# Opening quad of the attention phase split into two halves, with its loads, normalisation, transposes and semaphore counts rearranged

A Trainium2 kernel in raw Bass, reviewed for correctness before it was run.

## The reference

~~~python
import numpy as np
import jax
import jax.numpy as jnp
def _softmax(x, axis=-1):
    return jax.nn.softmax(x, axis=axis)
def _gelu(x):
    return jax.nn.gelu(x, approximate=True)
def _silu(x):
    return jax.nn.silu(x)
def _sigmoid(x):
    return jax.nn.sigmoid(x)
def _layernorm(x, axis=-1, eps=1e-05):
    m = jnp.mean(x, axis=axis, keepdims=True)
    v = jnp.var(x, axis=axis, keepdims=True)
    return (x - m) / jnp.sqrt(v + eps)
def _scatter_add(tgt, idx, src, axis=0):
    return tgt.at[idx].add(src)
def _segment_sum(src, seg, n):
    return jax.ops.segment_sum(src, seg, n)
kernel_name = 'mk_macaron_d1_jaxref_r4_37a46c'
def setup_inputs(seed: int=0):
    np.random.seed(seed)
    _w = jnp.asarray
    def _L0_attn_setup():
        import jax, jax.numpy as jnp
        import numpy as np
        H = 16
        def _split_heads(t):
            B, N, D = t.shape
            return t.reshape(B, N, H, D // H).transpose(0, 2, 1, 3)
        key = jax.random.key(seed)
        ks = jax.random.split(key, 9)
        B, N, D = (4, 1024, 256)
        mk = lambda k, shape: jax.random.normal(k, shape, dtype=jnp.float32) * 0.02
        return {'x': jax.random.normal(ks[0], (B, N, D), dtype=jnp.float32), 'Wq': mk(ks[1], (D, D)), 'bq': mk(ks[2], (D,)), 'Wk': mk(ks[3], (D, D)), 'bk': mk(ks[4], (D,)), 'Wv': mk(ks[5], (D, D)), 'bv': mk(ks[6], (D,)), 'Wo': mk(ks[7], (D, D)), 'bo': mk(ks[8], (D,))}
    _L0_attn_in = _L0_attn_setup()
    def _L0_ffn_setup():
        import jax, jax.numpy as jnp
        import numpy as np
        E = 8
        K = 2
        CF = 1.25
        key = jax.random.key(seed)
        kx, kr, kg, ku, kd = jax.random.split(key, 5)
        D, F = (256, 1024)
        x = jax.random.normal(kx, (4, 512, D), dtype=jnp.float32)
        router_w = 0.02 * jax.random.normal(kr, (E, D), dtype=jnp.float32)
        wg = jax.random.normal(kg, (E, D, F), dtype=jnp.float32) / np.sqrt(D)
        wu = jax.random.normal(ku, (E, D, F), dtype=jnp.float32) / np.sqrt(D)
        wd = jax.random.normal(kd, (E, F, D), dtype=jnp.float32) / np.sqrt(F)
        return {'x': x, 'router_w': router_w, 'wg': wg, 'wu': wu, 'wd': wd}
    _L0_ffn_in = _L0_ffn_setup()
    _d = {'L0_attn_x': _L0_attn_in['x'], 'L0_attn_Wq': _L0_attn_in['Wq'], 'L0_attn_bq': _L0_attn_in['bq'], 'L0_attn_Wk': _L0_attn_in['Wk'], 'L0_attn_bk': _L0_attn_in['bk'], 'L0_attn_Wv': _L0_attn_in['Wv'], 'L0_attn_bv': _L0_attn_in['bv'], 'L0_attn_Wo': _L0_attn_in['Wo'], 'L0_attn_bo': _L0_attn_in['bo'], 'L0_ffn_router_w': _L0_ffn_in['router_w'], 'L0_ffn_wg': _L0_ffn_in['wg'], 'L0_ffn_wu': _L0_ffn_in['wu'], 'L0_ffn_wd': _L0_ffn_in['wd']}
    _x0 = _d['L0_attn_x']
    _d['L0_attn_x'] = jax.random.normal(jax.random.fold_in(jax.random.key(seed), 1), (4, 2048, 256), dtype=_x0.dtype)
    del _x0
    return _d
def reference(L0_attn_x, L0_attn_Wq, L0_attn_bq, L0_attn_Wk, L0_attn_bk, L0_attn_Wv, L0_attn_bv, L0_attn_Wo, L0_attn_bo, L0_ffn_router_w, L0_ffn_wg, L0_ffn_wu, L0_ffn_wd):
    def _L0_attn_ref(x, Wq, bq, Wk, bk, Wv, bv, Wo, bo):
        import jax, jax.numpy as jnp
        import numpy as np
        H = 16
        def _split_heads(t):
            B, N, D = t.shape
            return t.reshape(B, N, H, D // H).transpose(0, 2, 1, 3)
        B, N, D = x.shape
        d_head = D // H
        s = (d_head ** 0.5) ** (-0.25)
        q = _split_heads(x @ Wq + bq)
        _ = x @ Wk + bk
        v = _split_heads(x @ Wv + bv)
        q = jax.nn.softmax(q, axis=-1) * s
        k = jax.nn.softmax(q, axis=-2) * s
        ctx = jnp.einsum('bhnd,bhne->bhde', k, v)
        attn = jnp.einsum('bhnd,bhde->bhne', q, ctx)
        attn = attn.transpose(0, 2, 1, 3).reshape(B, N, D)
        return attn @ Wo + bo
    def _L0_ffn_ref(x, router_w, wg, wu, wd):
        import jax, jax.numpy as jnp
        import numpy as np
        E = 8
        K = 2
        CF = 1.25
        B, L, D = x.shape
        xf = x.reshape(-1, D)
        N = xf.shape[0]
        capacity = max(1, int(CF * N / E))
        logits = xf @ router_w.T
        probs = jax.nn.softmax(logits, axis=-1)
        topw, topi = jax.lax.top_k(probs, K)
        topw = topw / (topw.sum(-1, keepdims=True) + 1e-06)
        fe = topi.reshape(-1)
        fw = topw.reshape(-1)
        ft = jnp.repeat(jnp.arange(N), K)
        order = jnp.lexsort((-fw, fe))
        se, sw, st = (fe[order], fw[order], ft[order])
        counts = jax.ops.segment_sum(jnp.ones_like(se), se, num_segments=E)
        starts = jnp.cumsum(counts) - counts
        rank = jnp.arange(N * K) - starts[se]
        keep = rank < capacity
        pos = jnp.where(keep, rank, capacity)
        disp = jnp.zeros((E, capacity + 1, D), x.dtype).at[se, pos].set(xf[st])
        disp = disp[:, :capacity]
        g = jnp.einsum('ecd,edf->ecf', disp, wg)
        u = jnp.einsum('ecd,edf->ecf', disp, wu)
        eo = jnp.einsum('ecf,efd->ecd', jax.nn.silu(g) * u, wd)
        gathered = eo[se, jnp.minimum(pos, capacity - 1)]
        contrib = gathered * (sw * keep.astype(x.dtype))[:, None]
        out = jnp.zeros_like(xf).at[st].add(contrib)
        return out.reshape(B, L, D)
    x = L0_attn_x
    x = x + 0.5 * _L0_ffn_ref(_layernorm(x, axis=-1), L0_ffn_router_w, L0_ffn_wg, L0_ffn_wu, L0_ffn_wd)
    x = x + _L0_attn_ref(_layernorm(x, axis=-1), L0_attn_Wq, L0_attn_bq, L0_attn_Wk, L0_attn_bk, L0_attn_Wv, L0_attn_bv, L0_attn_Wo, L0_attn_bo)
    x = x + 0.5 * _L0_ffn_ref(_layernorm(x, axis=-1), L0_ffn_router_w, L0_ffn_wg, L0_ffn_wu, L0_ffn_wd)
    return x
_drawn_inputs = setup_inputs
def setup_inputs(seed=0):
    import zlib
    import numpy as np
    out = dict(_drawn_inputs(seed))
    spreads = {}
    factors = {'L0_attn_Wq': 26.057,
     'L0_attn_bq': 200.0,
     'L0_attn_Wv': 8.0,
     'L0_attn_bv': 5.917,
     'L0_attn_Wo': 6.276}
    for name, (base, spread) in spreads.items():
        noise = np.random.default_rng([zlib.crc32(name.encode()), seed]).standard_normal(out[name].shape)
        drawn = base * np.exp(spread * noise) if base else spread * noise
        out[name] = jnp.asarray(drawn.astype(out[name].dtype))
    for name, factor in factors.items():
        out[name] = (out[name] * factor).astype(out[name].dtype)
    return out
~~~

## The kernel before

This version passed the check below.

Parts that the change does not touch are left out, as marked.

~~~python
import concourse.bass as bass
from concourse import mybir
from contextlib import ExitStack
from collections import namedtuple
def macaron_block(nc, x, wq, bq, wv, bv, wo, bo, router_w, wg, wu, wd, out):
    f32, f16, b16, i32, u32, i16 = (mybir.dt.float32, mybir.dt.float16, mybir.dt.bfloat16,
                               mybir.dt.int32, mybir.dt.uint32, mybir.dt.int16)
    ALU, ACT, AX = mybir.AluOpType, mybir.ActivationFunctionType, mybir.AxisListType
    add, sub, mult = ALU.add, ALU.subtract, ALU.mult
    P = 128
    B, SEQ, D = x.shape
    N = B * SEQ
    E, _, F = wg.shape
    C = int(1.25 * N / E)
    NT = N // P
    KD = D // P
    FT = F // P
    H = 16
    DH = D // H
    HS = float((DH ** 0.5) ** -0.25)
    QTOP = 2.0 ** 14
    BT = SEQ // P
    QUADS = BT // 4
    ST = C // P
    CH = 4
    CW = C // CH
    HB = 4
    UNITS = FT * CH
    PARTS = ((0,), (1, 2), (3, 4), (5, 6, 7), (8, 9))
    NEEDED_BY = [s * P // CW for s in range(ST)]
    READ_TILL = [((s + 1) * P - 1) // CW for s in range(ST)]
    G4 = 4
    PAIR = 2 * G4
    RING = 4
    STEPS = NT // PAIR
    TC = NT // G4
    LT = 8
    LP = NT // LT
    EPS = 1e-5
    XSCALE = 2.0 ** 10
    WTOP = 13
    LOOP_STEPS = 56 - 6 * QUADS
    HSHIFT = 2.0 ** -39
    ROUNDS = 5
    RADIX = 8
    HALF_BITS = 15
    LOWS = 1 << HALF_BITS
    CUTS = RADIX - 1
    BY_DVE = 5
    NEVER = float(1 << 20)
    ONE = 1 << 23
    ROUND = 1.5 * 2.0 ** 23
    HALF = (P - 1) / 2
# ... lines 54 to 58 left out
    with ctx:
        def sb(name, shape, dt):
            return ctx.enter_context(nc.sbuf_tensor(name, shape, dt))
        def sem(name):
            return ctx.enter_context(nc.semaphore(name))
        bank = [ctx.enter_context(nc.psum_tensor(f"bank{i}", [P, 512], f32)) for i in range(8)]
        RW = D + E
        rows_d = nc.dram_tensor("rows_d", [N, RW], f32, kind="Internal").ap()
        x1_d = nc.dram_tensor("x1_d", [N, D], f32, kind="Internal").ap()
# ... lines 68 to 195 left out
        s_bootx = sem("boot_scale_steps")
        s_passed = sem("waits_passed")
        s_atw = sem("attention_loaded")
        def ffn_sems(p):
# ... lines 200 to 210 left out
        class Chain:
            def __init__(self, eng, sm):
                self.eng, self.sm, self.base, self.n = eng, sm, 0, 0
            def mark(self, ins):
                self.n += 1
                return ins.then_inc(self.sm, 1)
            def wait(self):
                self.eng.wait_ge(self.sm, self.base + self.n)
            def step(self, ins):
                self.mark(ins)
                self.wait()
            def enter(self, i, per):
                self.start, self.per = self.base + self.n, per
                self.base, self.n = self.start + i * per, 0
            def leave(self, trips):
                assert self.n == self.per, (self.n, self.per)
                self.base, self.n = self.start + trips * self.per, 0
        gathered = [sem(f"gathered{j}") for j in range(len(PARTS))]
        turned = [sem(f"rows_turned{c}") for c in range(CH)]
        sems = [ffn_sems("a"), ffn_sems("b")]
        at_names = ("x1_in stat rstd xn hi lo q cent ex qs qhi qlo ekhi eklo gt gt_out "
                    "out x2 ctx ctm a m_amax m_max m_scale m_hi m_lo dstep").split()
        at = namedtuple("AttentionSems", at_names)(*(sem(f"at_{n}") for n in at_names))
        x1_first = sem("at_x1_first")
        xt_in = [sem(f"at_rows_turned{r}") for r in range(2)]
        qt_in = [sem(f"at_queries_turned{r}") for r in range(2)]
        block = ctx.enter_context(nc.Block())
        bank16 = [b[:, :].bitcast(f16) for b in bank]
        rows_stored = [sem(f"rows_stored{j}") for j in range(RING)]
        def stored(S, j, n):
            return 16 * (n + (2 * STEPS // RING + (G4 if j == 0 else 0) if S.first else 0))
        def settle(eng):
            eng.sem_inc(s_passed, 1)
        def scales(ch, v, a, s, inv):
            ch.step(v.tensor_scalar_max(s, a, 2.0 ** -20))
            ch.step(v.tensor_scalar(s.bitcast(i32), s.bitcast(i32), 0x7F800000, None, ALU.bitwise_and))
            ch.step(v.tensor_scalar(s.bitcast(i32), s.bitcast(i32), -1.0, float((254 + WTOP) * ONE), mult, add))
# ... lines 248 to 264 left out
        def bc(ap, axis, n):
            ap = ap.unsqueeze(axis)
            shape = list(ap.shape)
            shape[axis] = n
            return ap.to_broadcast(shape)
        def col(ap, i, n=1):
            return ap[:, i:i + n] if isinstance(i, int) else ap[:, bass.ds(i, n)]
        def wait_for(eng, sm, n):
            if not (isinstance(n, int) and n <= 0):
                eng.wait_ge(sm, n)
        def tiles(ap, t, n):
            return ap[:, t:t + n] if isinstance(t, int) else ap[:, bass.ds(t, n)]
        def two_moments(v, r, pair, t):
            two = tiles(xs, t + 2 * pair, 2).rearrange("p t d -> p d t")
            return v.bn_stats(moments[:, r, 2 * pair:2 * pair + 2, :].rearrange("p g s -> p (g s)"), two)
        def variance_of(v, r):
            return v.tensor_scalar(rstd[:, r, :], moments[:, r, :, 2], XSCALE ** -2 / D, EPS * XSCALE ** -2, mult, add)
        def batches(eng, body):
            body(-1, range(QUADS))
            body(0, range(QUADS))
            with eng.Fori(0, B - 2) as i:
                body(i + 1, range(QUADS))
            body(B - 1, range(QUADS - 1))
        def quad(b, j):
            b, j = b + j // QUADS, j % QUADS
            return None if isinstance(b, int) and not 0 <= b < B else (b, j)
        def quads(b, j):
            s = j + 1
            return [quad(b, s + n) for n in (3, 2, 1, 0, -1, -1 - QUADS)]
        def nothing(n):
            pass
        def route_part(ap, h):
            return ap[:, 0:PAIR * FIRST] if h == 0 else ap[:, PAIR * FIRST:NT]
        def in_batches(b):
            return not isinstance(b, int) or 0 <= b < B
        at_rows = [rows[:, j] for j in range(RING)]
        at_xt = [xt2[:, :, :, :, :].rearrange("p h t c n -> p (h t) c n"),
                 wgu[1][:, :, :, :].rearrange("p a k f -> p (a k f)")[:, 0:G4 * 2 * D].rearrange(
                     "p (t c n) -> p t c n", t=G4, c=2 * KD)]
        def turned_by(q):
            b, j = q
            return 16 * (QUADS // 2 * b + j // 2 + 1)
        xt2_flat = xt2[:, :, :, :, :].rearrange("p h t c n -> p h (t c n)")
        FIRST = STEPS - 2
        TURN_BANK = (0, 3)
        SPLIT_FROM = 2
        AMAX_JOIN, AMAX_TURN, AMAX_TOP, AMAX_SPREAD = 25, 28, 30, 31
        AMAX_AT = {u: (k // 4, k % 4) for k, u in enumerate((7, 10, 13, *range(16, 25)))}
        PIECE_AT = {5 + i + i // 2: i for i in range(LP)}
        PE_PIECE_AT = {u + 2: i for u, i in PIECE_AT.items()}
        READ_AT = 20
        @block.gpsimd
        def _(pool):
            gs = Chain(pool, s_gstep)
            gs.mark(pool.memset(ident[:, :], 0.0))
# ... lines 320 to 355 left out
            def gather(S, n):
                pool.wait_ge(S.ids_ready, n + 1)
                settle(pool)
                for j, blocks in enumerate(PARTS):
                    for s in blocks:
                        pool.indirect_dma_start(
                            out=gat_w[:, s, :], out_offset=None, in_=rows_d,
                            in_offset=bass.IndirectOffsetOnAxis(ap=id_next[:, s:s + 1], axis=0),
                            bounds_check=N - 1).then_inc(gathered[j], 16)
            def expert(S, e, dst, last):
                if not last:
                    for i in range(LP):
# ... lines 368 to 377 left out
            def ffn(S, dst, head, beside):
                def power(q, r):
                    pool.wait_ge(S.stat_ready, q + 1)
                    pool.tensor_tensor(rstd[:, r, :], rstd[:, r, :], mhalf[:, :], ALU.pow).then_inc(S.rstd_ready, 1)
                def low(q, r):
                    pool.wait_ge(S.hi_ready, q + 1)
                    j = q % RING
                    pool.tensor_tensor(rows[:, j, :, D:2 * D], xn[:, r, :, :], rows[:, j, :, 0:D],
                                       sub).then_inc(S.lo_ready, 1)
                def step(i, beside):
                    power(2 * i + 1, 1)
# ... lines 389 to 400 left out
                low(2 * STEPS - 2, 0)
                low(2 * STEPS - 1, 1)
                for j in range(RING):
                    pool.wait_ge(rows_stored[j], stored(S, j, 2 * STEPS // RING + (G4 if j == 0 else 0)))
                gather(S, 0)
                pool.wait_ge(S.kept, 16 * (1 if S is sems[0] else B * QUADS))
                pool.sem_inc(S.landed, 1)
                with pool.Fori(0, E - 1) as e:
                    expert(S, e, dst, False)
                expert(S, E - 1, dst, True)
            def power(b, j):
                q, r = QUADS * b + j, j % 2
                pool.wait_ge(at.stat, q + 1)
                pool.tensor_tensor(rstd[:, r, :], rstd[:, r, :], mhalf[:, :], ALU.pow).then_inc(at.rstd, 1)
                pool.wait_ge(at.rstd, 2 * q + 1)
                pool.tensor_tensor(nmean[:, r, :], nmean[:, r, :], rstd[:, r, :], mult).then_inc(at.rstd, 1)
            def norm_low(b, j):
                pool.wait_ge(at.hi, QUADS * b + j + 1)
                pool.tensor_tensor(at_rows[j][:, :, D:2 * D], xn[:, j % 2, :, :], at_rows[j][:, :, 0:D],
                                   sub).then_inc(at.lo, 1)
            def queries_low(b, j):
                pool.wait_ge(at.qhi, QUADS * b + j + 1)
                pool.tensor_tensor(qrow[:, j % 2, :, D:2 * D], qb[:, j % 2], qrow[:, j % 2, :, 0:D],
                                   sub).then_inc(at.qlo, 1)
            def keys_low(b, j):
                pool.wait_ge(at.ekhi, QUADS * b + j + 1)
                pool.tensor_tensor(ekrow[:, j % 2, :, D:2 * D], ekb[:, j % 2], ekrow[:, j % 2, :, 0:D],
                                   sub).then_inc(at.eklo, 1)
            def body(b, steps):
                for j in steps:
                    far, ahead, _, now, _, _ = quads(b, j)
                    if ahead:
# ... lines 433 to 442 left out
        def _(sp):
# ... lines 444 to 453 left out
            def load_x(loaded, src_v, i):
                sp.dma_start(pair(xs, i), pair(src_v, i)).then_inc(loaded, 16)
            def load_quad(loaded, src_v, q):
                sp.dma_start(col(xs, q * G4, G4), col(src_v, q * G4, G4)).then_inc(loaded, 16)
            def ffn_in(S, src_v):
                load_quad(S.loaded, src_v, 0)
# ... lines 460 to 473 left out
            def load_raw(S, n):
# ... lines 475 to 477 left out
                for m, (loaded, split) in enumerate(((S.raw_g, S.gu_lo), (S.raw_u, S.gu_lo), (S.raw_d, S.d_lo))):
                    sp.wait_ge(split, n * (4 if m < 2 else 2))
                    sp.dma_start(raw_dst[m], src[m]).then_inc(loaded, 16)
            def turn_rows(S, n, units=None):
# ... lines 482 to 503 left out
            ffn_in(sems[0], x_v)
            sp.dma_start(x1_v, xs[:, :, :]).then_inc(sems[0].kept, 16)
            for dst, src in ((wv32[:, :, :], wv.rearrange("(k p) d -> p k d", p=P)),
                             (wo32[:, :, :], wo.rearrange("(k p) d -> p k d", p=P)),
                             (bo_b[:, :], bo.unsqueeze(0).to_broadcast([P, D]))):
                sp.dma_start(dst, src).then_inc(s_atw, 16)
            sp.dma_start(bv_p[:, :], bv.rearrange("(k p) -> p k", p=P), allow_slow_non_contiguous=True).then_inc(s_atw, 16)
            experts(sems[0])
            def load_quads(n, q, quads):
                wait_for(sp, at.x1_in, 16 * n)
                sp.dma_start(xs[:, q * G4:(q + quads) * G4], x1_v[:, q * G4:(q + quads) * G4]).then_inc(at.x1_in, 16)
            def keep(q):
                sp.wait_ge(at.x2, 2 * q + 2 + 2)
                settle(sp)
                sp.dma_start(col(o_v, q * G4, G4), col(xs, q * G4, G4)).then_inc(sems[1].kept, 16)
            def turn_x(b, j):
                q = QUADS * b + j
                sp.wait_ge(at.lo, q + 1)
                settle(sp)
                wait_for(sp, at.q, 2 * (q - 1))
                settle(sp)
                sp.dma_start_transpose(at_xt[j % 2].rearrange("p t c n -> p (t c) n"),
                                       at_rows[j].rearrange("p t c -> p (t c)")).then_inc(xt_in[j % 2], 16)
            def turn_q(b, j):
                q = QUADS * b + j
                sp.wait_ge(at.qlo, q + 1)
                settle(sp)
                wait_for(sp, at.out, 2 * (q + 1 - QUADS))
                settle(sp)
                sp.dma_start_transpose(qT[:, G4 * j:G4 * (j + 1)].rearrange("p t c n -> p (t c) n"),
                                       qrow[:, j % 2].rearrange("p t c -> p (t c)")).then_inc(qt_in[j % 2], 16)
            def body(b, steps):
                for j in steps:
                    _, ahead, _, _, past, done = quads(b, j)
                    late = not (isinstance(b, int) and b == 0) and j < 2
                    if past and not late:
                        turn_q(*past)
                    if past and late and j == 1:
                        turn_q(b, 0)
                    if ahead:
                        turn_x(*ahead)
                    if past and late and j == 1:
                        turn_q(*past)
                    if done and j:
                        keep(QUADS * done[0] + j - 1)
                        if j == QUADS - 1:
                            keep(QUADS * done[0] + j)
                    if isinstance(b, int) and b == -1:
                        load_quads(j, QUADS + j, 1)
                    if isinstance(b, int) and b == 0:
                        load_quads(QUADS + j, 2 * QUADS + j * (B - 2), B - 2)
            for j in range(2):
                load_quad(x1_first, x1_v, j)
                sp.wait_ge(x1_first, 16 * j + 16)
            sp.dma_start(xs[:, 2 * G4:BT], x1_v[:, 2 * G4:BT]).then_inc(x1_first, 16)
            batches(sp, body)
            last = (B - 1) * QUADS
            turn_q(B - 1, QUADS - 1)
            keep(last - 2)
            keep(last - 1)
            for i in range(3):
                store_rows(sems[1], i)
            keep(last)
            keep(last + 1)
            store_rows(sems[1], 3)
            keep(last + 2)
            store_rows(sems[1], 4)
            keep(last + 3)
            for i in range(5, STEPS):
                store_rows(sems[1], i)
# ... lines 574 to 577 left out
        def _(act):
            def split_hi(m, h, done):
                r, hi, _ = halves(m, h)
                act.activation(hi, r, ACT.Copy, scale=sc_next[:, m:m + 1] if m < 2 else sc_cur[:, 2:3]).then_inc(done, 1)
            def ffn_in(S, head, beside):
                def high(i, r):
# ... lines 584 to 589 left out
                    act.wait_ge(S.xn_ready, q + 1)
                    act.activation(rows[:, j, :, 0:D], xn[:, r, :, :], ACT.Copy).then_inc(S.hi_ready, 1)
                def turned(q):
                    for k in range(2):
                        act.wait_ge(S.turned, 2 * q + k + 1)
                        wait_for(act, S.logit_ready, 2 * q + k - 1)
                        act.activation(xt2_flat[:, k, :], bank16[TURN_BANK[k]], ACT.Copy).then_inc(S.turned_ok, 1)
                def logits_out(i):
                    act.wait_ge(S.logit_ready, 4 * i + 4)
                    act.activation(col(lg, PAIR * i, PAIR).rearrange("p t e -> p (t e)"), bank[2][:, 0:PAIR * E], ACT.Copy,
                                   scale=rws[:, 6:7]).then_inc(S.logit_out, 1)
                def step(i, beside):
                    high(i, 0)
# ... lines 603 to 630 left out
                for r in range(2 * ROUNDS):
                    act.wait_ge(S.cuts_ready, r + 1)
                    for k in range(BY_DVE, CUTS):
                        act.activation(masks[:, k, :], key, ACT.Sign, scale=-1.0, bias=cand[:, k:k + 1]).then_inc(S.signed, 1)
                    act.wait_ge(S.counted, 2 * r + 1)
                    act.activation(parts[:, :], bank[4][:, 0:CUTS * E], ACT.Copy).then_inc(S.parts_ready, 1)
            def unit_silu(S, e, u):
                act.wait_ge(S.g_ready, UNITS * e + u + 1)
                act.wait_ge(S.h32_ready, UNITS * e + u + 1)
                act.activation(act_s[:, u % 2, :], bank[u % 2][:, 0:CW], ACT.Silu,
                               scale=sc_cur[:, 3:4]).then_inc(S.s_ready, 1)
            def unit_hi(S, e, u):
                c, f = divmod(u, FT)
                act.wait_ge(S.h32_ready, UNITS * e + u + 1 + 2)
                act.activation(hid[:, 0, f, c * CW:(c + 1) * CW], h32[:, u % HB, :], ACT.Copy).then_inc(S.hhi_ready, 1)
            def expert(S, e, last):
                act.wait_ge(S.cur_ready, e + 1)
                for u in range(UNITS):
# ... lines 649 to 657 left out
                for s in range(ST):
# ... lines 659 to 662 left out
                    act.activation(stage[:, s, :], bank[4 + s % 2][:, 0:D], ACT.Copy,
                                   scale=w_fac[:, s:s + 1]).then_inc(S.d_out, 1)
                    k = s - SPLIT_FROM
                    if not last and 0 <= k < 4:
# ... lines 667 to 671 left out
            def ffn(S, head, beside):
                if S is sems[0]:
                    act.wait_ge(s_boot, 6)
                    act.activation(rwh[:, 0, :], rw8[:, :], ACT.Copy, scale=rws[0:E, 0:1]).then_inc(s_boota, 1)
                else:
                    act.wait_ge(at.q, 2 * B * QUADS)
                ffn_in(S, head, beside)
                act.wait_ge(S.scales_ready, 1)
                for j in range(2, RING):
                    act.wait_ge(rows_stored[j], stored(S, j, 2 * STEPS // RING))
                for loaded in (S.raw_g, S.raw_u):
                    act.wait_ge(loaded, 16)
                for k in range(4):
                    split_hi(k % 2, k // 2, S.gu_hi)
                act.wait_ge(S.kept, 16 * (1 if S is sems[0] else B * QUADS))
                with act.Fori(0, E - 1) as e:
                    expert(S, e, False)
                expert(S, E - 1, True)
            def norm_x(b, j):
                q, r = QUADS * b + j, j % 2
                act.wait_ge(at.rstd, 2 * q + 2)
                wait_for(act, at.lo, q - 1)
                for g in range(G4):
                    last = act.activation(xn[:, r, g, :], tiles(xs, G4 * q + g, 1)[:, 0], ACT.Identity,
                                          scale=rstd[:, r, g:g + 1], bias=nmean[:, r, g:g + 1])
                last.then_inc(at.xn, 1)
            def norm_hi(b, j):
                q, r = QUADS * b + j, j % 2
                act.wait_ge(at.xn, q + 1)
                wait_for(act, at.gt, q - 3)
                act.activation(at_rows[j][:, :, 0:D], xn[:, r, :, :], ACT.Copy).then_inc(at.hi, 1)
            def queries_exp(b, j):
                act.wait_ge(at.cent, QUADS * b + j + 1)
                act.activation(qb[:, j % 2], qb[:, j % 2], ACT.Exp, scale=rws[:, 7:8]).then_inc(at.ex, 1)
            def keys_exp(b, j):
                q, r = QUADS * b + j, j % 2
                act.wait_ge(at.qs, q + 1)
                wait_for(act, at.eklo, q - 1)
                wait_for(act, at.gt, q - 1)
                act.activation(ekb[:, r], qb[:, r], ACT.Exp, scale=1.0 / QTOP)
                act.activation(ekrow[:, r, :, 0:D], qb[:, r], ACT.Exp, scale=1.0 / QTOP).then_inc(at.ekhi, 1)
            def queries_hi(b, j):
                q, r = QUADS * b + j, j % 2
                if j >= 2 or not (isinstance(b, int) and b == 0):
                    act.wait_ge(qt_in[r], turned_by((b, j - 2)))
                act.activation(qrow[:, r, :, 0:D], qb[:, r], ACT.Copy).then_inc(at.qhi, 1)
            def m2_hi(m):
                act.wait_ge(at.m_scale, m + 1)
                act.activation(m2h[:, 0], m2f, ACT.Copy, scale=mx2[:, 2:3]).then_inc(at.m_hi, 1)
            def products_out(m):
                act.wait_ge(at.gt, QUADS * (m + 1))
                act.activation(gt_s, bank[4][:, :].rearrange("p (k d) -> p k d", k=KD), ACT.Copy,
                               scale=1.0 / XSCALE).then_inc(at.gt_out, 1)
            def body(b, steps):
                for j in steps:
# ... lines 727 to 746 left out
            act.activation(wq16[:, 0, :, :], wq32[:, :, :], ACT.Copy, scale=rws[:, 1:2])
            act.activation(bq_part[:, 0], bq32[:, :], ACT.Copy, scale=rws[0:2, 1:2]).then_inc(s_boota, 1)
            batches(act, body)
            ffn(sems[1], 1, attention_end)
        @block.vector
        def _(dve):
# ... lines 753 to 806 left out
            def split_lo(m, h, done):
                r, hi, lo = halves(m, h)
                dve.scalar_tensor_tensor(lo, r, sc_next[:, m:m + 1] if m < 2 else sc_cur[:, 2:3], hi,
                                         mult, sub).then_inc(done, 1)
            def ffn_in(S, ch, wait_x, head, beside):
                def stats(i, r):
# ... lines 813 to 816 left out
                def variance(r):
                    variance_of(dve, r).then_inc(S.stat_ready, 1)
                def means(i, r):
                    dve.wait_ge(S.rstd_ready, 2 * i + r + 1)
# ... lines 821 to 829 left out
                def turn(i, r):
                    n = r ^ 1
                    stats(i + r, n)
                    means(i, r)
                    ch.wait()
                    settle(dve)
                    norm(i, r, 0)
# ... lines 837 to 845 left out
                stats(0, 0)
                ch.wait()
                variance(0)
                beside(0)
# ... lines 850 to 854 left out
                means(STEPS - 1, 1)
                ch.wait()
                for tile in range(G4):
                    norm(STEPS - 1, 1, tile)
            def route(S, ch):
                def top_two(h):
                    lgs, mask, ex, rest = (route_part(t, h) for t in (lg, top_mask, t1, t3))
                    m1, m2, m3, m4 = (route_part(t, h) for t in (v1, v2, v3, v4))
                    ed = bc(edesc[:, :], 1, PAIR * (FIRST if h == 0 else STEPS - FIRST))
                    dve.wait_ge(S.logit_out, (FIRST if h == 0 else STEPS) + 1)
                    ch.step(dve.tensor_reduce(m1, lgs, AX.X, ALU.max))
                    dve.tensor_tensor(lgs, lgs, bc(m1, 2, E), sub).then_inc(S.cent_ready, 1)
                    dve.wait_ge(S.cent_ready, h + 1)
                    ch.step(dve.scalar_tensor_tensor(mask, lgs, 0.0, ed, ALU.is_equal, mult))
# ... lines 869 to 936 left out
                ch.step(dve.scalar_tensor_tensor(kT[:, :], highs, thr_f[:, :], lows, sub, add))
                dve.tensor_scalar(key, kT[:, :], float(LOWS - 1), -1.0, ALU.min, ALU.max).then_inc(S.cuts_ready, 1)
                dve.wait_ge(S.cuts_ready, ROUNDS + 1)
                for r in range(ROUNDS, 2 * ROUNDS):
# ... lines 941 to 967 left out
            def positions(ch, e, n):
# ... lines 969 to 972 left out
                for twin in range(2):
                    ch.mark(dve.scalar_tensor_tensor(pos_a[:, e:e + n, :, twin].rearrange("p e t -> p t e"), back, HALF, p,
                                                     add, sub))
                ch.wait()
            def list_piece(S, n, i):
                r, at = i % 2, slice(i * LT, (i + 1) * LT)
# ... lines 979 to 1001 left out
            def unit_lo(S, e, u):
                c, f = divmod(u, FT)
                dve.wait_ge(S.hhi_ready, UNITS * e + u + 1)
                dve.tensor_tensor(hid[:, 1, f, c * CW:(c + 1) * CW], h32[:, u % HB, :],
                                  hid[:, 0, f, c * CW:(c + 1) * CW], sub).then_inc(S.h_ready, 1)
            def expert(S, ch, e, last):
                n = e + 1
                dve.wait_ge(S.scales_ready, e + 1)
                ch.mark(dve.tensor_copy(sc_cur[:, 2:3], sc_next[:, 2:3]))
                ch.mark(dve.tensor_scalar(sc_cur[:, 4:5], sc_next[:, 0:1], HSHIFT, None, mult))
                ch.mark(dve.tensor_scalar(sc_cur[:, 5:6], sc_next[:, 3:4], sc_next[:, 4:5], sc_next[:, 5:6], mult, mult))
                ch.wait()
                dve.tensor_scalar(sc_cur[:, 3:4], sc_next[:, 3:4], 1.0 / XSCALE, None, mult).then_inc(S.cur_ready, 1)
                for u in range(UNITS):
                    unit(S, e, u)
# ... lines 1017 to 1038 left out
                    if u == AMAX_JOIN and not S.scaled:
                        ch.wait()
                        settle(dve)
                        dve.tensor_reduce(am[:, :], am4[:, :, :], AX.X, ALU.max).then_inc(S.amax_ready, 1)
# ... lines 1043 to 1065 left out
                expert(S, ch, E - 1, True)
            ch = Chain(dve, at.dstep)
            def attention_start():
                attention_constants()
                dve.wait_ge(s_atw, 16 * 4)
                for k in range(KD):
                    ch.mark(dve.tensor_scalar(mbv[:, k, :], same_h[:, :], bv_p[:, k:k + 1], None, mult))
                dve.wait_ge(at.a, 1)
                ch.step(dve.tensor_scalar(bvo[:, :, :].rearrange("p k d -> p (k d)"), bank[7][:, :], HS, None, mult))
                ch.mark(dve.scalar_tensor_tensor(bvo[:, :, :], bc(bo_b[:, :], 1, KD), 1.0 / (H * HS), bvo[:, :, :], mult, add))
            def stats(b, j):
                q, r = QUADS * b + j, j % 2
                if isinstance(b, int) and b == 0:
                    dve.wait_ge(x1_first, 16 * min(j + 1, 3))
                elif isinstance(b, int) and b == 1:
                    dve.wait_ge(at.x1_in, 16 * (j + 1))
                elif j == 0:
                    dve.wait_ge(at.x1_in, 16 * 2 * QUADS)
                wait_for(dve, at.xn, q - 1)
                for pair in range(2):
                    ch.mark(two_moments(dve, r, pair, G4 * q))
                ch.wait()
                dve.tensor_scalar(nmean[:, r, :], moments[:, r, :, 1], -1.0, None, mult)
                variance_of(dve, r).then_inc(at.stat, 1)
            def finish(b, j):
                q = QUADS * b + j
                for k in range(2):
                    dve.wait_ge(at.out, 2 * q + k + 1)
                    settle(dve)
                    x_k = tiles(xs, G4 * q + 2 * k, 2)
                    dve.scalar_tensor_tensor(x_k, bank[6 + k][:, :].rearrange("p (t d) -> p t d", t=2), mx2[:, 4:5],
                                             x_k, mult, add).then_inc(at.x2, 1)
# ... lines 1098 to 1101 left out
            def center(b, j):
                q, q3 = QUADS * b + j, heads_of(j)
                part = [slice(k * 2 * H, (k + 1) * 2 * H) for k in range(2)]
                for k in range(2):
                    dve.wait_ge(at.q, 2 * q + k + 1)
                    ch.mark(dve.tensor_reduce(qmax[:, part[k]], by_head(bank[2 + k][:, :]), AX.X, ALU.max))
                ch.wait()
                wait_for(dve, at.qlo, q - 1)
                for k in range(2):
# ... lines 1111 to 1123 left out
            def m2_out(m):
                dve.wait_ge(at.a, m + 2)
                for k in range(KD):
                    ch.mark(dve.scalar_tensor_tensor(m2f[:, k, :], bank[7][:, k * D:(k + 1) * D], zr[:, k:k + 1],
                                                     bvo[:, k, :], mult, add))
                ch.wait()
                dve.tensor_reduce(mx2[:, 0:1], m2f, AX.XY, ALU.max, apply_absolute_value=True).then_inc(at.m_amax, 1)
            def m2_top(m):
# ... lines 1132 to 1137 left out
            def m2_lo(m):
                dve.wait_ge(at.m_hi, m + 1)
                dve.scalar_tensor_tensor(m2h[:, 1], m2f, mx2[:, 2:3], m2h[:, 0], mult, sub).then_inc(at.m_lo, 1)
            def m2_sums(m):
                dve.wait_ge(at.gt, QUADS * (m + 1))
# ... lines 1143 to 1180 left out
                if n == 4:
                    m2_sums(B - 1)
                if n in (5, 7, 8, 9, 10):
                    {5: m2_ctx, 7: m2_out, 8: m2_top, 9: m2_scale, 10: m2_lo}[n](B - 1)
                if n >= 14 and n % 2 == 0:
                    finish(B - 1, n // 2 - 7)
            def x_loaded(i, r):
                first = isinstance(i, int) and i == 0
                dve.wait_ge(sems[0].loaded, 16 * (r + 1 if first else i + 2))
            ffn(sems[0], x_loaded, 1, router)
            attention_start()
            batches(dve, looped)
            dve.wait_ge(at.lo, B * QUADS)
            ffn(sems[1], lambda i, r: dve.wait_ge(at.x2, 4 * i + 4 + 2), 5, attention_end)
        @block.tensor
        def _(pe):
            pe.wait_ge(s_gstep, 4)
            pe.wait_ge(s_boot, 4)
            pe.transpose(bank[6][0:2, 0:P], rwa[:, :], ident[:, :]).then_inc(s_bootpe, 1)
            pe.wait_ge(s_boot, 5)
            pe.matmul(bank[6][:, P:P + 2], rw_top[:, :].to_broadcast([2, P]), ident[0:2, 0:2], start=True,
                      stop=True).then_inc(s_bootpe, 1)
            pe.wait_ge(s_boot, 7)
            for a in range(2):
                for k in range(KD):
                    o = (a * KD + k) * E
                    last = pe.transpose(bank16[7][:, o:o + E], rwh[:, a, k * P:(k + 1) * P], ident16[0:E, 0:E])
            last.then_inc(s_bootpe, 1)
            pe.wait_ge(s_boot, 8)
            HALVES = ((0, 0), (0, 1), (1, 0))
# ... lines 1211 to 1256 left out
            def route(S):
# ... lines 1258 to 1260 left out
                for g in range(G4):
                    last = pe.transpose(bank[3][:, g * P:(g + 1) * P], wT[:, g * P:(g + 1) * P], ident[:, :])
                last.then_inc(S.wt_turned, 1)
                def tally(r, k, last):
                    if k < BY_DVE:
                        pe.wait_ge(S.masked, BY_DVE * r + k + 1)
# ... lines 1267 to 1291 left out
                for g in range(G4):
                    last = pe.transpose(back[:, g], rT[:, g * P:(g + 1) * P], ident[:, :])
                last.then_inc(S.back_turned, 1)
            def list_piece(S, n, i):
                pe.wait_ge(S.hot_a_ready, LP * n + i + 1)
                pe.wait_ge(S.hot_v_ready, LP * n + i + 1)
                for t in range(LT):
                    last = pe.matmul(bank[6][:, 0:2 * ST], hot_a[:, i % 2, t, :],
                                     hot_v[:, i % 2, t].rearrange("p v s -> p (v s)"),
                                     start=(i == 0 and t == 0), stop=(i == LP - 1 and t == LT - 1))
                last.then_inc(S.piece_used, 1)
            def expert(S, e, last):
                n = e + 1
                for u in range(UNITS):
# ... lines 1306 to 1308 left out
                    if u in (0, FT // 2):
                        pe.wait_ge(S.gu_lo, 4 * e + (2 if u == 0 else 4))
                    for m, (free, done) in enumerate(((S.s_ready, S.g_ready), (S.h32_ready, S.u_ready))):
                        pe.wait_ge(free, UNITS * e + u + 1)
# ... lines 1313 to 1338 left out
                with pe.Fori(0, E - 1) as e:
                    expert(S, e, False)
                expert(S, E - 1, True)
            def attention_start():
                for k in range(KD):
                    if k == 0:
                        pe.wait_ge(at.dstep, KD)
                    i = pe.matmul(bank[7][:, k * D:(k + 1) * D], mbv[:, k, :], wo32[:, k, :], start=True, stop=True)
                i.then_inc(at.a, 1)
            def queries(b, j, k):
                q = QUADS * b + j
                wait_for(pe, at.cent, q)
                if k == 0:
                    pe.wait_ge(xt_in[j % 2], turned_by((b, j)))
                for t in range(2):
                    for n, (a, w) in enumerate(HALVES):
                        for d in range(KD):
                            i = pe.matmul(bank[2 + k][:, t * D:(t + 1) * D], at_xt[j % 2][:, 2 * k + t, a * KD + d, :],
                                          wq16[:, w, d, :], start=(n == 0 and d == 0), stop=False)
                    i = pe.matmul(bank[2 + k][:, t * D:(t + 1) * D], bq_one[:, :], bq16[:, :], start=False, stop=True)
                i.then_inc(at.q, 1)
            def keys(b, j):
                pe.wait_ge(at.eklo, QUADS * b + j + 1)
                for t in range(G4):
                    for m in range(KD):
                        for n, (a, w) in enumerate(HALVES):
                            pe.matmul(bank[4][:, m * D:(m + 1) * D], at_rows[j][:, t, a * D + m * P:a * D + (m + 1) * P],
                                      ekrow[:, j % 2, t, w * D:(w + 1) * D], start=(j == t == m == n == 0),
# ... lines 1367 to 1448 left out
_INS = ['L0_attn_x', 'L0_attn_Wq', 'L0_attn_bq', 'L0_attn_Wv', 'L0_attn_bv', 'L0_attn_Wo', 'L0_attn_bo',
        'L0_ffn_router_w', 'L0_ffn_wg', 'L0_ffn_wu', 'L0_ffn_wd']
def kernel(**inputs):
# ... lines 1452 to 1457 left out
    for name in _INS:
        a = _np.ascontiguousarray(inputs[name])
        arrays[f"in_{name}"] = a
        args.append(nc.dram_tensor(f"in_{name}", a.shape, _mybir.dt.from_np(a.dtype), kind="ExternalInput").ap())
    x = arrays["in_L0_attn_x"]
    out = nc.dram_tensor("out_x", x.shape, _mybir.dt.from_np(x.dtype), kind="ExternalOutput").ap()
# ... lines 1464 to 1467 left out
~~~

## The change

The first quad of the attention phase has no earlier work to hide behind, so its chain of load, statistics, normalisation, hi/lo split and transpose is cut into two halves of two tiles that overlap. The first queries can then start on the first half's transpose, signalled by the new semaphore `xt_first`, while the second half is still under way. The remaining `x1` loads are moved behind the first transposes, so that they do not compete with the opening chain. The helper `made` shifts every later wait on `at.stat`, `at.rstd`, `at.xn`, `at.hi` and `at.lo` by the extra increments.

~~~diff
--- before.py
+++ after.py
@@ -231,8 +231,9 @@
         at_names = ("x1_in stat rstd xn hi lo q cent ex qs qhi qlo ekhi eklo gt gt_out "
                     "out x2 ctx ctm a m_amax m_max m_scale m_hi m_lo dstep").split()
         at = namedtuple("AttentionSems", at_names)(*(sem(f"at_{n}") for n in at_names))
         x1_first = sem("at_x1_first")
+        xt_first = sem("at_rows_turned_first")
         xt_in = [sem(f"at_rows_turned{r}") for r in range(2)]
         qt_in = [sem(f"at_queries_turned{r}") for r in range(2)]
         block = ctx.enter_context(nc.Block())
         bank16 = [b[:, :].bitcast(f16) for b in bank]
@@ -276,10 +277,10 @@
             return ap[:, t:t + n] if isinstance(t, int) else ap[:, bass.ds(t, n)]
         def two_moments(v, r, pair, t):
             two = tiles(xs, t + 2 * pair, 2).rearrange("p t d -> p d t")
             return v.bn_stats(moments[:, r, 2 * pair:2 * pair + 2, :].rearrange("p g s -> p (g s)"), two)
-        def variance_of(v, r):
-            return v.tensor_scalar(rstd[:, r, :], moments[:, r, :, 2], XSCALE ** -2 / D, EPS * XSCALE ** -2, mult, add)
+        def variance_of(v, r, part=slice(0, G4)):
+            return v.tensor_scalar(rstd[:, r, part], moments[:, r, part, 2], XSCALE ** -2 / D, EPS * XSCALE ** -2, mult, add)
         def batches(eng, body):
             body(-1, range(QUADS))
             body(0, range(QUADS))
             with eng.Fori(0, B - 2) as i:
@@ -303,8 +304,13 @@
                      "p (t c n) -> p t c n", t=G4, c=2 * KD)]
         def turned_by(q):
             b, j = q
             return 16 * (QUADS // 2 * b + j // 2 + 1)
+        def made(n):
+            return n + 1 if not isinstance(n, int) or n > 0 else n
+        def opens(b, j):
+            return isinstance(b, int) and b == 0 and j == 0
+        HALVED = (slice(0, G4 // 2), slice(G4 // 2, G4))
         xt2_flat = xt2[:, :, :, :, :].rearrange("p h t c n -> p h (t c n)")
         FIRST = STEPS - 2
         TURN_BANK = (0, 3)
         SPLIT_FROM = 2
@@ -409,16 +415,19 @@
                     expert(S, e, dst, False)
                 expert(S, E - 1, dst, True)
             def power(b, j):
                 q, r = QUADS * b + j, j % 2
-                pool.wait_ge(at.stat, q + 1)
-                pool.tensor_tensor(rstd[:, r, :], rstd[:, r, :], mhalf[:, :], ALU.pow).then_inc(at.rstd, 1)
-                pool.wait_ge(at.rstd, 2 * q + 1)
-                pool.tensor_tensor(nmean[:, r, :], nmean[:, r, :], rstd[:, r, :], mult).then_inc(at.rstd, 1)
+                for n, part in enumerate(HALVED) if opens(b, j) else ((made(q + 1) - 1, slice(0, G4)),):
+                    pool.wait_ge(at.stat, n + 1)
+                    pool.tensor_tensor(rstd[:, r, part], rstd[:, r, part], mhalf[:, part], ALU.pow).then_inc(at.rstd, 1)
+                    pool.wait_ge(at.rstd, 2 * n + 1)
+                    pool.tensor_tensor(nmean[:, r, part], nmean[:, r, part], rstd[:, r, part], mult).then_inc(at.rstd, 1)
             def norm_low(b, j):
-                pool.wait_ge(at.hi, QUADS * b + j + 1)
-                pool.tensor_tensor(at_rows[j][:, :, D:2 * D], xn[:, j % 2, :, :], at_rows[j][:, :, 0:D],
-                                   sub).then_inc(at.lo, 1)
+                q = QUADS * b + j
+                for n, part in enumerate(HALVED) if opens(b, j) else ((made(q + 1) - 1, slice(0, G4)),):
+                    pool.wait_ge(at.hi, n + 1)
+                    pool.tensor_tensor(at_rows[j][:, part, D:2 * D], xn[:, j % 2, part, :], at_rows[j][:, part, 0:D],
+                                       sub).then_inc(at.lo, 1)
             def queries_low(b, j):
                 pool.wait_ge(at.qhi, QUADS * b + j + 1)
                 pool.tensor_tensor(qrow[:, j % 2, :, D:2 * D], qb[:, j % 2], qrow[:, j % 2, :, 0:D],
                                    sub).then_inc(at.qlo, 1)
@@ -517,14 +526,16 @@
                 settle(sp)
                 sp.dma_start(col(o_v, q * G4, G4), col(xs, q * G4, G4)).then_inc(sems[1].kept, 16)
             def turn_x(b, j):
                 q = QUADS * b + j
-                sp.wait_ge(at.lo, q + 1)
-                settle(sp)
-                wait_for(sp, at.q, 2 * (q - 1))
-                settle(sp)
-                sp.dma_start_transpose(at_xt[j % 2].rearrange("p t c n -> p (t c) n"),
-                                       at_rows[j].rearrange("p t c -> p (t c)")).then_inc(xt_in[j % 2], 16)
+                for n, part in enumerate(HALVED) if opens(b, j) else ((made(q + 1) - 1, slice(0, G4)),):
+                    sp.wait_ge(at.lo, n + 1)
+                    settle(sp)
+                    wait_for(sp, at.q, 2 * (q - 1))
+                    settle(sp)
+                    sp.dma_start_transpose(at_xt[j % 2][:, part].rearrange("p t c n -> p (t c) n"),
+                                           at_rows[j][:, part].rearrange("p t c -> p (t c)")).then_inc(
+                                               xt_first if opens(b, j) and n == 0 else xt_in[j % 2], 16)
             def turn_q(b, j):
                 q = QUADS * b + j
                 sp.wait_ge(at.qlo, q + 1)
                 settle(sp)
@@ -547,16 +558,19 @@
                     if done and j:
                         keep(QUADS * done[0] + j - 1)
                         if j == QUADS - 1:
                             keep(QUADS * done[0] + j)
-                    if isinstance(b, int) and b == -1:
-                        load_quads(j, QUADS + j, 1)
+                    if isinstance(b, int) and b == -1 and j:
+                        if j == 1:
+                            sp.wait_ge(x1_first, 16 * 3)
+                            sp.dma_start(xs[:, 2 * G4:BT], x1_v[:, 2 * G4:BT]).then_inc(x1_first, 16)
+                        load_quads(j - 1, QUADS + j - 1, 2 if j == QUADS - 1 else 1)
                     if isinstance(b, int) and b == 0:
-                        load_quads(QUADS + j, 2 * QUADS + j * (B - 2), B - 2)
-            for j in range(2):
-                load_quad(x1_first, x1_v, j)
-                sp.wait_ge(x1_first, 16 * j + 16)
-            sp.dma_start(xs[:, 2 * G4:BT], x1_v[:, 2 * G4:BT]).then_inc(x1_first, 16)
+                        load_quads(QUADS - 1 + j, 2 * QUADS + j * (B - 2), B - 2)
+            for n, at_tiles in enumerate((HALVED[0], HALVED[1], slice(G4, 2 * G4))):
+                if n:
+                    sp.wait_ge(x1_first, 16 * n)
+                sp.dma_start(xs[:, at_tiles], x1_v[:, at_tiles]).then_inc(x1_first, 16)
             batches(sp, body)
             last = (B - 1) * QUADS
             turn_q(B - 1, QUADS - 1)
             keep(last - 2)
@@ -688,17 +702,23 @@
                     expert(S, e, False)
                 expert(S, E - 1, True)
             def norm_x(b, j):
                 q, r = QUADS * b + j, j % 2
-                act.wait_ge(at.rstd, 2 * q + 2)
-                wait_for(act, at.lo, q - 1)
-                for g in range(G4):
-                    last = act.activation(xn[:, r, g, :], tiles(xs, G4 * q + g, 1)[:, 0], ACT.Identity,
-                                          scale=rstd[:, r, g:g + 1], bias=nmean[:, r, g:g + 1])
-                last.then_inc(at.xn, 1)
+                for n, part in enumerate(HALVED) if opens(b, j) else ((made(q + 1) - 1, slice(0, G4)),):
+                    act.wait_ge(at.rstd, 2 * n + 2)
+                    wait_for(act, at.lo, made(q - 1))
+                    for g in range(part.start, part.stop):
+                        last = act.activation(xn[:, r, g, :], tiles(xs, G4 * q + g, 1)[:, 0], ACT.Identity,
+                                              scale=rstd[:, r, g:g + 1], bias=nmean[:, r, g:g + 1])
+                    last.then_inc(at.xn, 1)
+                    if opens(b, j):
+                        act.wait_ge(at.xn, n + 1)
+                        act.activation(at_rows[j][:, part, 0:D], xn[:, r, part, :], ACT.Copy).then_inc(at.hi, 1)
             def norm_hi(b, j):
                 q, r = QUADS * b + j, j % 2
-                act.wait_ge(at.xn, q + 1)
+                if opens(b, j):
+                    return
+                act.wait_ge(at.xn, made(q + 1))
                 wait_for(act, at.gt, q - 3)
                 act.activation(at_rows[j][:, :, 0:D], xn[:, r, :, :], ACT.Copy).then_inc(at.hi, 1)
             def queries_exp(b, j):
                 act.wait_ge(at.cent, QUADS * b + j + 1)
@@ -1074,15 +1094,23 @@
                 ch.step(dve.tensor_scalar(bvo[:, :, :].rearrange("p k d -> p (k d)"), bank[7][:, :], HS, None, mult))
                 ch.mark(dve.scalar_tensor_tensor(bvo[:, :, :], bc(bo_b[:, :], 1, KD), 1.0 / (H * HS), bvo[:, :, :], mult, add))
             def stats(b, j):
                 q, r = QUADS * b + j, j % 2
+                if opens(b, j):
+                    for n, part in enumerate(HALVED):
+                        dve.wait_ge(x1_first, 16 * n + 16)
+                        ch.mark(two_moments(dve, r, n, 0))
+                        ch.wait()
+                        dve.tensor_scalar(nmean[:, r, part], moments[:, r, part, 1], -1.0, None, mult)
+                        variance_of(dve, r, part).then_inc(at.stat, 1)
+                    return
                 if isinstance(b, int) and b == 0:
-                    dve.wait_ge(x1_first, 16 * min(j + 1, 3))
+                    dve.wait_ge(x1_first, 16 * min(j + 2, 4))
                 elif isinstance(b, int) and b == 1:
-                    dve.wait_ge(at.x1_in, 16 * (j + 1))
+                    dve.wait_ge(at.x1_in, 16 * min(j + 1, QUADS - 1))
                 elif j == 0:
-                    dve.wait_ge(at.x1_in, 16 * 2 * QUADS)
-                wait_for(dve, at.xn, q - 1)
+                    dve.wait_ge(at.x1_in, 16 * (2 * QUADS - 1))
+                wait_for(dve, at.xn, made(q - 1))
                 for pair in range(2):
                     ch.mark(two_moments(dve, r, pair, G4 * q))
                 ch.wait()
                 dve.tensor_scalar(nmean[:, r, :], moments[:, r, :, 1], -1.0, None, mult)
@@ -1189,9 +1217,9 @@
                 dve.wait_ge(sems[0].loaded, 16 * (r + 1 if first else i + 2))
             ffn(sems[0], x_loaded, 1, router)
             attention_start()
             batches(dve, looped)
-            dve.wait_ge(at.lo, B * QUADS)
+            dve.wait_ge(at.lo, made(B * QUADS))
             ffn(sems[1], lambda i, r: dve.wait_ge(at.x2, 4 * i + 4 + 2), 5, attention_end)
         @block.tensor
         def _(pe):
             pe.wait_ge(s_gstep, 4)
@@ -1347,9 +1375,11 @@
                 i.then_inc(at.a, 1)
             def queries(b, j, k):
                 q = QUADS * b + j
                 wait_for(pe, at.cent, q)
-                if k == 0:
+                if opens(b, j) and k == 0:
+                    pe.wait_ge(xt_first, 16)
+                elif k == 0 or opens(b, j):
                     pe.wait_ge(xt_in[j % 2], turned_by((b, j)))
                 for t in range(2):
                     for n, (a, w) in enumerate(HALVES):
                         for d in range(KD):
~~~

## The check

The check is the build for the chip, then a run in the instruction-level simulator with its race detector on. The run must end, and the outputs must be finite and agree with the reference within bounds. The ways it can end:

A. it passes
B. a data race: two accesses to the same memory (SBUF, PSUM or DRAM) that nothing orders, a PSUM bank conflict among them
C. a semaphore race: a wait that different increments can meet, or an increment or clear that is not ordered with a wait and can change what the wait sees
D. deadlock or hang: instructions wait on each other for ever, whether the build finds the cycle, the simulator stops, or the run times out
E. NaN or inf turns up in an output or on the way
F. wrong values: finite, but they differ from the reference by more than the check allows
G. a read of memory that was never written or still holds another tile's data, or an access out of bounds
H. the build refuses the kernel: no space, an operand or instruction that the hardware rules do not allow, or a check of the builder such as low-precision accumulation
I. the chip stops the program with an error

## The review, before the run

Here `QUADS` = 4, `G4` = 4 and B = 4. The split applies only where `opens(b, j)` holds, which is quad 0 reached as the integers (0, 0) from `body(-1)`. Inside the loop b is symbolic, so the split cannot be taken there.

**Counts shifted by `made`.**
- `at.stat`, `at.xn`, `at.hi` and `at.lo` now stand at q+2 after quad q ≥ 1. The loops use n = `made(q + 1) - 1` = q+1 and wait for n+1 = q+2. This holds for integer and symbolic q.
- `at.rstd` stands at 4 after quad 0 and at 2q+4 after quad q. `power` waits for 2n+1 = 2q+3 and `norm_x` for 2n+2 = 2q+4. In the opening the values are 1, 2, 3, 4.
- Reuse of `xn`, `rstd` and `nmean` two quads later waits for `made(q - 1)` = q, which means quads 0 to q-2 are done. For q = 0 and 1 the value is not positive and the wait is skipped, as before.
- The end wait `made(B * QUADS)` = 17 equals the total of `at.lo`.

**Loads.**
- `x1_first` gets tiles 0–1 (16), 2–3 (32), 4–7 (48) and 8–15 (64). Each DMA is issued only after the preceding value has been waited for. DVE waits for 16 and 32, then `16 * min(j + 2, 4)` = 48, 64, 64.
- `at.x1_in` gets quad 4 (16), quad 5 (32), quads 6 and 7 (48), then four double quads up to 112. DVE waits for 16, 32, 48, 48, then `16 * (2 * QUADS - 1)` = 112. Coverage of quads 4 to 15 is complete.

**Deadlock.** The load of tiles 8–15 now sits behind `turn_x(0, 0)`, and `stats(0, 2)` needs it. `turn_x(0, 0)` needs `at.lo` = 2. That needs only quad 0's statistics, power, norm and low parts, whose inputs come from the first two loads. Pool tests `if ahead:` first in its step, so `norm_low(0, 0)` appears to precede any power step that needs quad 2. `stats(0, 1)` needs 48, which is issued before the batches. No cycle appears.

**Transposes.** The first half raises `xt_first` and the second raises `xt_in[0]` to 16, which equals `turned_by((0, 0))`. `queries` with k = 0 reads tiles 0–1 of `at_xt[0]` and waits for `xt_first`. With k = 1 it reads tiles 2–3 and takes the `elif ... or opens(b, j)` branch. Quad 2's transpose into the same buffer still waits for `at.q` ≥ 2. Both halves are contiguous: 1024 fp16 columns into eight 128-column blocks. Both come from SP, so they are one transpose stream.

**Overlap inside quad 0.** All halves touch disjoint elements of `moments`, `nmean`, `rstd`, `xn` and `rows[:, 0]`. The early high copy waits for its own `at.xn` value, and `norm_hi` returns for this quad, so nothing is counted twice. `rows[:, 0]` is written earlier than before. DVE has by then passed `dve.wait_ge(at.a, 1)`, so the experts' matmuls are finished.

**Same-engine order.** Pool's multiply for half 0 and power for half 1 both raise `at.rstd`, with no wait on the multiply between them. ACT's wait for 2 relies on Pool's increments arriving in order. The two final `low` calls of the FFN head also raise one semaphore back to back, and that version passed.

**Chain counts.** `stats(0, 0)` still makes two marks, and it is outside the loop that asserts the count.

**Numerics.** The arithmetic is unchanged; only the grouping differs.

**Least trust.** The omitted lines deserve the least trust. A wait there on `at.lo` or `at.xn` with the old count would pass one quad early, and one on `at.x1_in` for its old total of 128 would never pass. The visible users were all adjusted consistently. One extra semaphore could also exceed the budget, though nothing indicates it.

Chances: A 87%, B 4%, C 2%, D 3%, E 0.5%, F 1%, G 0.5%, H 1.5%, I 0.5%.

Forecast: A

## The result

The version passed the check. It also gave the right result on a Trainium2 chip.

## Which parts matter

Each of these was run through the same check:

- the change without its part at lines 413 to 526 (from `pool.wait_ge(at.stat, q + 1)`) of the kernel before: failed with a data race ("RaceCondition: Single-core race (core 0) / WRITE(rstd) without proper synchronization with prior op WRITE(rstd) which is Pool instruction #282, but this WRITE is only synchronized with Pool instructions through #251. / Prior Instruction I-419 :  PL TensorTensor wait:S[at_stat]>=1 out=[dt.float32@rstd_set:[[8, 128], [1, 4]]] in=[dt.float32@rstd_set:[[8, 128], [1, 4]], dt.float32@mhalf_set:[[4, 128], [1, 4]]] op=AluOpType.pow  update:S[at_rstd]++1")
- the change without its part at lines 551 to 558 (from `if isinstance(b, int) and b == -1:`) of the kernel before: deadlocked ("DeadlockException: Deadlock detected! / simulate(): machine quiescent with 18 timeline(s) still parked — deadlock: /   core 0 I-1092: parked on SemWait { wait: SyncWait { sync_type: semaphore, id: 224, ant_name: Some("at_lo"), wait_mode: sem_ge_imm, wait_value: Some(4), wait_reg: None }, receive_overhead_ns: 0 }")
- the change without its part at lines 692 to 1084 (from `act.wait_ge(at.rstd, 2 * q + 2)`) of the kernel before: failed with a data race ("RaceCondition: Single-core race (core 0) / READ(xs) without proper synchronization with prior op WRITE(xs) that updates at_x1_first to 32, but this READ only waited on at_x1_first >= 16. The prior op is SDMA packets on HWDGE queue of SP (qSPDynamicHW) engines 0,1,2,3,4,5,6,7,8,9,10,11,12,13,14,15 (#142 on engine 0). / Prior Instruction I-1071 :  SP DMACopy wait:S[at_x1_first]>=16 out=[dt.float32@xs_set+512:[[16384, 128], [256, 2], [1, 256]]] in=[dt.float32@x1_d_set+65536:[[256, 128], [32768, 2], [1, 256]]] queue=qSPDynamicHW mode=Copy oob_is_err=True cce")

## Why

The opening quad is cut into two halves, and every engine in its chain has to agree on what one step of a semaphore means. Three runs with a part left out each show one place where they no longer agree.

**`rstd` between DVE and Pool.** DVE now raises `at.stat` once per half. In `power`, half n waits with `pool.wait_ge(at.stat, n + 1)` and, of `rstd`, touches only `rstd[:, r, part]`. DVE may therefore write the variance of tiles 2–3 while Pool works on tiles 0–1.

With the Pool and SP part left out, the run failed with a race on `rstd`. The prior write was a Pool pow of width four that waited only for `S[at_stat]>=1`. The later write is not printed. The code points to DVE's second `variance_of(dve, r, part)`.

**`xs` between SP and DVE.** The first load now carries two tiles, so 16 on `x1_first` covers tiles 0–1 only. New `stats(0, 0)` waits `16 * n + 16` before each pair.

With the ACT and DVE part left out, old `stats` waited for 16 and then read all four tiles. The detector named the load at `xs_set+512` as the unordered write. That is element 512, or tile 2 at 256 per tile, and it brings `at_x1_first` to 32.

**Totals on `x1_first`.** The new loads raise it to 64: two half quads, quad 1, and tiles 8–15. DVE waits 16, 32, then 48, 64, 64.

With the old loads kept, SP issues three loads before `batches` and no later printed line raises the semaphore, so it ends at 48. DVE's `16 * min(j + 2, 4)` asks for 64 in `stats(0, 2)`. That is an unreachable count, not a cycle.

SP's `turn_x(0, 2)` stands later, inside `batches`, and waits for `at.lo` = q+2 = 4. This fits the printed `at_lo` wait with `wait_value: Some(4)`. The message does not name the engine. The other printed wait of that value, ACT's `norm_x` for quad 4, sits behind an `at.rstd` wait that would hold first.

**The moved load does not close a cycle.** In `body(-1)`, `ahead` becomes (0, 0) at j = 1. There SP runs `turn_x(0, 0)`, then waits for 48 and issues tiles 8–15. Quad 0 needs only the first two loads. Quad 1 needs 48, whose load is issued before `batches`.

**`made`.** `at.stat`, `at.xn`, `at.hi` and `at.lo` each carry one extra increment, and `at.rstd` carries two. For q ≥ 1, `made(q + 1) - 1` gives n = q+1, so waits become q+2, 2q+3 and 2q+4. Non-positive values stay non-positive, so the first reuse waits are still skipped. A wait left at its old value would pass one quad early (not run for a single wait).

**`xt_first`.** The first half's transpose has its own semaphore. Had both halves raised `xt_in[0]`, quad 0 alone would bring it to 32. `turned_by((0, 2))` is also 32, so queries of quad 2 could read old rows. The k = 0 wait of 16 could also be filled by completions of both transposes, which the Trainium skill's page "DMA: Bandwidth & Descriptors" warns about (not run). `elif k == 0 or opens(b, j)` supplies the second wait for k = 1.

**`at.x1_in`.** Seven loads bring it to 112, matching `16 * (2 * QUADS - 1)`. Waits of 16, 32 and 48 cover quads 4 to 7.

**Not settled.** No run isolates the edit in `queries`, the helper `made` or DVE's final wait. Their correctness rests on the full version passing and on the counts above. Users of these semaphores in lines left out were not read.

## On a chip

Nothing shown says whether the simulator models how transposing DMAs in flight affect each other; the skill's "DMA: Bandwidth & Descriptors" says two transposing streams can silently corrupt each other, and every `dma_start_transpose` printed here is issued from SP, hence one stream. A Trainium2 run gave the right result, but nothing shown says whether that holds under every timing.

## The review in hindsight

The forecast was right. The deciding step was treating each semaphore as a ledger: the review listed `x1_first` as 16, 32, 48, 64 against DVE's waits, and `at.x1_in` up to 112. It also saw that all halves touch "disjoint elements of `moments`, `nmean`, `rstd`, `xn` and `rows[:, 0]`". The runs with parts left out failed on just such points: a full-width `rstd` write, a full-quad `xs` read after 16, and a wait for 64 with only 48 available.

One step was lighter than it could be. The deadlock paragraph said `norm_low(0, 0)` "appears to precede" the power step that needs quad 2, without evaluating `quads`. Doing so places `ahead` = (0, 0) and `far` = (0, 1) at j = 1 of `body(-1)`, so quad 2 enters only at j = 2. The review also did not say why the first transpose needs a semaphore of its own, which `turned_by((0, 2))` = 32 explains.

## What to carry to other kernels

When one step of a pipeline is split into parts, change producer and consumer of every buffer in the chain together: a consumer that keeps the full width after waiting for the first part races with the second, as the `rstd` and `xs` runs show. Recompute the final total of each semaphore whose number of increments changed, and compare it with the largest wait; a wait for 64 against a total of 48 deadlocked here. Where a wait must tell one DMA's completion from that of another in flight, give each its own semaphore or wait between the two; separate semaphores alone do not make two transposing streams safe together.
